# Closing phase of the adaLN minGRU/expert kernel: high half of the last expert result moved to VectorE, and the order of norm-3, attention and gating work on ScalarE and TensorE changed

A Trainium2 kernel in raw Bass, reviewed for correctness before it was run.

## The reference

~~~python
import numpy as np
import jax
import jax.numpy as jnp
def _softmax(x, axis=-1):
    return jax.nn.softmax(x, axis=axis)
def _gelu(x):
    return jax.nn.gelu(x, approximate=True)
def _silu(x):
    return jax.nn.silu(x)
def _sigmoid(x):
    return jax.nn.sigmoid(x)
def _layernorm(x, axis=-1, eps=1e-05):
    m = jnp.mean(x, axis=axis, keepdims=True)
    v = jnp.var(x, axis=axis, keepdims=True)
    return (x - m) / jnp.sqrt(v + eps)
def _scatter_add(tgt, idx, src, axis=0):
    return tgt.at[idx].add(src)
def _segment_sum(src, seg, n):
    return jax.ops.segment_sum(src, seg, n)
kernel_name = 'mk_adaln_d1_jaxref_r8_e23a3e'
def setup_inputs(seed: int=0):
    np.random.seed(seed)
    _w = jnp.asarray
    def _L0_attn_setup():
        import jax, jax.numpy as jnp
        import numpy as np
        HID = 128
        EXP = 512
        def _min_gru(x_in, Wz, bz, Wh, bh):
            z = jax.nn.sigmoid(jnp.einsum('bse,ef->bsf', x_in, Wz) + bz)
            h_tilde = jnp.einsum('bse,ef->bsf', x_in, Wh) + bh
            a = 1.0 - z
            b = z * h_tilde
            def combine(c1, c2):
                a1, b1 = c1
                a2, b2 = c2
                return (a2 * a1, a2 * b1 + b2)
            _, h = jax.lax.associative_scan(combine, (a, b), axis=1)
            return h
        key = jax.random.key(seed)
        ks = jax.random.split(key, 11)
        s = lambda fan_in: 1.0 / np.sqrt(fan_in)
        return {'x': jax.random.normal(ks[0], (4, 256, HID), dtype=jnp.float32), 'W1': jax.random.uniform(ks[1], (HID, EXP), jnp.float32, -s(HID), s(HID)), 'b1': jax.random.uniform(ks[2], (EXP,), jnp.float32, -s(HID), s(HID)), 'W2': jax.random.uniform(ks[3], (HID, EXP), jnp.float32, -s(HID), s(HID)), 'b2': jax.random.uniform(ks[4], (EXP,), jnp.float32, -s(HID), s(HID)), 'Wz': jax.random.uniform(ks[5], (EXP, EXP), jnp.float32, -s(EXP), s(EXP)), 'bz': jax.random.uniform(ks[6], (EXP,), jnp.float32, -s(EXP), s(EXP)), 'Wh': jax.random.uniform(ks[7], (EXP, EXP), jnp.float32, -s(EXP), s(EXP)), 'bh': jax.random.uniform(ks[8], (EXP,), jnp.float32, -s(EXP), s(EXP)), 'Wo': jax.random.uniform(ks[9], (EXP, HID), jnp.float32, -s(EXP), s(EXP)), 'bo': jax.random.uniform(ks[10], (HID,), jnp.float32, -s(EXP), s(EXP))}
    _L0_attn_in = _L0_attn_setup()
    def _L0_ffn_setup():
        import jax, jax.numpy as jnp
        import numpy as np
        MICRO_BATCHES = 2
        TOP_K = 2
        LN_EPS = 1e-05
        B, S, D = (4, 512, 128)
        E = 8
        DFF = 4 * D
        def _layernorm(x, g, b):
            mu = jnp.mean(x, axis=-1, keepdims=True)
            var = jnp.mean(jnp.square(x - mu), axis=-1, keepdims=True)
            return (x - mu) * jax.lax.rsqrt(var + LN_EPS) * g + b
        key = jax.random.key(seed)
        ks = jax.random.split(key, 12)
        sd = 1.0 / np.sqrt(D)
        sf = 1.0 / np.sqrt(DFF)
        return {'x': jax.random.normal(ks[0], (B, S, D), dtype=jnp.float32), 'ln_g': jnp.ones((D,), jnp.float32), 'ln_b': jnp.zeros((D,), jnp.float32), 'attn_w': jax.random.normal(ks[1], (D, D), jnp.float32) * sd, 'attn_b': jnp.zeros((D,), jnp.float32), 'gate_w': jax.random.normal(ks[2], (D, E), jnp.float32) * sd, 'w1': jax.random.normal(ks[3], (E, D, DFF), jnp.float32) * sd, 'b1': jnp.zeros((E, DFF), jnp.float32), 'w2': jax.random.normal(ks[4], (E, DFF, D), jnp.float32) * sf, 'b2': jnp.zeros((E, D), jnp.float32), 'next_w': jax.random.normal(ks[5], (D, D), jnp.float32) * sd, 'next_b': jnp.zeros((D,), jnp.float32)}
    _L0_ffn_in = _L0_ffn_setup()
    _L0_c = _w((lambda *s: np.random.randn(*s).astype(np.float32) * 0.05)(4, 128))
    _L0_wmod = _w((lambda *s: np.random.randn(*s).astype(np.float32) * 0.05)(128, 6 * 128) * 128 ** (-0.5))
    _d = {'L0_attn_x': _L0_attn_in['x'], 'L0_attn_W1': _L0_attn_in['W1'], 'L0_attn_b1': _L0_attn_in['b1'], 'L0_attn_W2': _L0_attn_in['W2'], 'L0_attn_b2': _L0_attn_in['b2'], 'L0_attn_Wz': _L0_attn_in['Wz'], 'L0_attn_bz': _L0_attn_in['bz'], 'L0_attn_Wh': _L0_attn_in['Wh'], 'L0_attn_bh': _L0_attn_in['bh'], 'L0_attn_Wo': _L0_attn_in['Wo'], 'L0_attn_bo': _L0_attn_in['bo'], 'L0_ffn_ln_g': _L0_ffn_in['ln_g'], 'L0_ffn_ln_b': _L0_ffn_in['ln_b'], 'L0_ffn_attn_w': _L0_ffn_in['attn_w'], 'L0_ffn_attn_b': _L0_ffn_in['attn_b'], 'L0_ffn_gate_w': _L0_ffn_in['gate_w'], 'L0_ffn_w1': _L0_ffn_in['w1'], 'L0_ffn_b1': _L0_ffn_in['b1'], 'L0_ffn_w2': _L0_ffn_in['w2'], 'L0_ffn_b2': _L0_ffn_in['b2'], 'L0_ffn_next_w': _L0_ffn_in['next_w'], 'L0_ffn_next_b': _L0_ffn_in['next_b'], 'L0_c': _L0_c, 'L0_wmod': _L0_wmod}
    _x0 = _d['L0_attn_x']
    _d['L0_attn_x'] = jax.random.normal(jax.random.fold_in(jax.random.key(seed), 1), (4, 1024, 128), dtype=_x0.dtype)
    del _x0
    return _d
def reference(L0_attn_x, L0_attn_W1, L0_attn_b1, L0_attn_W2, L0_attn_b2, L0_attn_Wz, L0_attn_bz, L0_attn_Wh, L0_attn_bh, L0_attn_Wo, L0_attn_bo, L0_ffn_ln_g, L0_ffn_ln_b, L0_ffn_attn_w, L0_ffn_attn_b, L0_ffn_gate_w, L0_ffn_w1, L0_ffn_b1, L0_ffn_w2, L0_ffn_b2, L0_ffn_next_w, L0_ffn_next_b, L0_c, L0_wmod):
    def _L0_attn_ref(x, W1, b1, W2, b2, Wz, bz, Wh, bh, Wo, bo):
        import jax, jax.numpy as jnp
        import numpy as np
        HID = 128
        EXP = 512
        def _min_gru(x_in, Wz, bz, Wh, bh):
            z = jax.nn.sigmoid(jnp.einsum('bse,ef->bsf', x_in, Wz) + bz)
            h_tilde = jnp.einsum('bse,ef->bsf', x_in, Wh) + bh
            a = 1.0 - z
            b = z * h_tilde
            def combine(c1, c2):
                a1, b1 = c1
                a2, b2 = c2
                return (a2 * a1, a2 * b1 + b2)
            _, h = jax.lax.associative_scan(combine, (a, b), axis=1)
            return h
        x_in = jax.nn.silu(jnp.einsum('bsd,de->bse', x, W1) + b1)
        x_skip = jax.nn.silu(jnp.einsum('bsd,de->bse', x, W2) + b2)
        h = _min_gru(x_in, Wz, bz, Wh, bh)
        return jnp.einsum('bse,ed->bsd', x_skip + h, Wo) + bo
    def _L0_ffn_ref(x, ln_g, ln_b, attn_w, attn_b, gate_w, w1, b1, w2, b2, next_w, next_b):
        import jax, jax.numpy as jnp
        import numpy as np
        MICRO_BATCHES = 2
        TOP_K = 2
        LN_EPS = 1e-05
        B, S, D = (4, 512, 128)
        E = 8
        DFF = 4 * D
        def _layernorm(x, g, b):
            mu = jnp.mean(x, axis=-1, keepdims=True)
            var = jnp.mean(jnp.square(x - mu), axis=-1, keepdims=True)
            return (x - mu) * jax.lax.rsqrt(var + LN_EPS) * g + b
        Bx, Sx, Dx = x.shape
        N = Bx * Sx
        x_flat = x.reshape(N, Dx)
        x_attn = _layernorm(x_flat, ln_g, ln_b) @ attn_w + attn_b + x_flat
        logits = x_attn @ gate_w
        _ = jax.lax.top_k(logits, TOP_K)
        tpe = N // (MICRO_BATCHES * E)
        g = x_attn.reshape(MICRO_BATCHES, E, tpe, Dx)
        h = jax.nn.gelu(jnp.einsum('metd,edf->metf', g, w1) + b1[None, :, None, :], approximate=False)
        y = jnp.einsum('metf,efd->metd', h, w2) + b2[None, :, None, :]
        out = jax.nn.gelu(y @ next_w + next_b, approximate=False)
        return out.reshape(Bx, Sx, Dx)
    x = L0_attn_x
    mod = (_silu(L0_c) @ L0_wmod).reshape(L0_c.shape[0], 6, 1, -1)
    sa, ca, ga, sb, cb, gb = (mod[:, 0], mod[:, 1], mod[:, 2], mod[:, 3], mod[:, 4], mod[:, 5])
    ga = (2 * (ga >= 0) - 1) * jnp.maximum(jnp.abs(ga), 0.25)
    gb = (2 * (gb >= 0) - 1) * jnp.maximum(jnp.abs(gb), 0.25)
    h = _layernorm(x, axis=-1) * (1 + ca) + sa
    x = x + ga * _L0_attn_ref(h, L0_attn_W1, L0_attn_b1, L0_attn_W2, L0_attn_b2, L0_attn_Wz, L0_attn_bz, L0_attn_Wh, L0_attn_bh, L0_attn_Wo, L0_attn_bo)
    h = _layernorm(x, axis=-1) * (1 + cb) + sb
    x = x + gb * _L0_ffn_ref(h, L0_ffn_ln_g, L0_ffn_ln_b, L0_ffn_attn_w, L0_ffn_attn_b, L0_ffn_gate_w, L0_ffn_w1, L0_ffn_b1, L0_ffn_w2, L0_ffn_b2, L0_ffn_next_w, L0_ffn_next_b)
    return x
_drawn_inputs = setup_inputs
def setup_inputs(seed=0):
    import zlib
    import numpy as np
    out = dict(_drawn_inputs(seed))
    spreads = {'L0_ffn_ln_g': (1.0, 0.6),
     'L0_ffn_ln_b': (0.0, 0.671),
     'L0_ffn_attn_b': (0.0, 0.724),
     'L0_ffn_b1': (0.0, 0.682),
     'L0_ffn_b2': (0.0, 0.487),
     'L0_ffn_next_b': (0.0, 0.449)}
    factors = {'L0_attn_W1': 3.833,
     'L0_attn_b1': 8.0,
     'L0_attn_b2': 8.0,
     'L0_attn_Wz': 8.0,
     'L0_attn_bz': 35.841,
     'L0_attn_Wh': 3.456,
     'L0_attn_bh': 8.0,
     'L0_attn_bo': 7.965}
    for name, (base, spread) in spreads.items():
        noise = np.random.default_rng([zlib.crc32(name.encode()), seed]).standard_normal(out[name].shape)
        drawn = base * np.exp(spread * noise) if base else spread * noise
        out[name] = jnp.asarray(drawn.astype(out[name].dtype))
    for name, factor in factors.items():
        out[name] = (out[name] * factor).astype(out[name].dtype)
    return out
~~~

## The kernel before

This version passed the check below.

Parts that the change does not touch are left out, as marked.

~~~python
from contextlib import ExitStack
import concourse.bass as bass
from concourse import mybir
F32 = mybir.dt.float32
F16 = mybir.dt.float16
ALU = mybir.AluOpType
ACT = mybir.ActivationFunctionType
P = 128
WSCALE = 64.0
UNSCALE = 1.0 / WSCALE
EPS = 1e-5
def adaln_mingru_experts(nc, x, W1, b1, W2, b2, Wz, bz, Wh, bh, Wo, bo, ln_g, ln_b, attn_w, attn_b,
                         ew1, eb1, ew2, eb2, next_w, next_b, cond, wmod, out):
    B, S, D = x.shape
    EXP = W1.shape[1]
    E = ew1.shape[0]
    J = EXP // P
    HALVES = 2
    CHUNKS = E
    SPAN = B * S // (HALVES * CHUNKS)
    TILES = HALVES * SPAN // P
    N = HALVES * SPAN
    PER_SEQ = S // SPAN
    assert D == P and N == 512 and ew1.shape[2] == EXP and CHUNKS % PER_SEQ == 0 and B == 4
    R_B1, R_B2, R_BZ, R_BH = 0, J, 2 * J, 3 * J
    R_BO = 4 * J
    R_G, R_LB, R_AB, R_NB = R_BO + 1, R_BO + 2, R_BO + 3, R_BO + 4
    R_EB2 = R_BO + 5
    R_EB1 = R_EB2 + E
    ROWS = R_EB1 + E * J
    T_SCALE1, T_SHIFT1, T_GATE1, T_GATE1_BO, T_GATE2 = range(5)
    TABLES = 5
# ... lines 33 to 37 left out
    with ExitStack() as ctx:
        def sb(name, shape, dt=F32):
            return ctx.enter_context(nc.sbuf_tensor(name, shape, dt))
        def sem(name):
            return ctx.enter_context(nc.semaphore(name))
        def bank(name):
            return ctx.enter_context(nc.psum_tensor(name, [P, N], F32))
# ... lines 45 to 110 left out
        s_wz_hi, s_rows_ready = sem("s_wz_hi"), sem("s_rows_ready")
        s_w_hi, s_w_lo = sem("s_w_hi"), sem("s_w_lo")
        s_stats = {n: sem(f"s_stats{n}") for n in (1, 2, 3)}
        s_mv = {n: sem(f"s_mv{n}") for n in (1, 2, 3)}
        s_var = {n: sem(f"s_var{n}") for n in (1, 2, 3)}
        s_rstd = {n: sem(f"s_rstd{n}") for n in (1, 2, 3)}
        s_n1, s_u2, s_h2, s_n3 = sem("s_n1"), sem("s_u2"), sem("s_h2"), sem("s_n3")
        s_passed = sem("s_passed")
        s_n1T_psum, s_xm, s_xm_lo = sem("s_n1T_psum"), sem("s_xm"), sem("s_xm_lo")
        s_xin_psum, s_xin, s_xin_hi, s_xin_lo = sem("s_xin_psum"), sem("s_xin"), sem("s_xin_hi"), sem("s_xin_lo")
        s_skip_psum, s_skip = sem("s_skip_psum"), sem("s_skip")
        s_z_psum, s_z = sem("s_z_psum"), sem("s_z")
        s_h_psum, s_b, s_scan, s_carry = sem("s_h_psum"), sem("s_b"), sem("s_scan"), sem("s_carry")
        s_sum, s_s_hi, s_s = sem("s_sum"), sem("s_s_hi"), sem("s_s")
        s_e_hi, s_e_lo = sem("s_e_hi"), sem("s_e_lo")
        s_o_psum, s_oT, s_oT_psum, s_x1 = sem("s_o_psum"), sem("s_oT"), sem("s_oT_psum"), sem("s_x1")
        s_h2T_psum, s_h2T, s_n3T_psum, s_n3T, s_n3T_lo = (
            sem("s_h2T_psum"), sem("s_h2T"), sem("s_n3T_psum"), sem("s_n3T"), sem("s_n3T_lo"))
        s_attn_psum, s_xa, s_xa_hi, s_xa_lo = sem("s_attn_psum"), sem("s_xa"), sem("s_xa_hi"), sem("s_xa_lo")
        s_up_psum, s_up, s_up_lo = sem("s_up_psum"), sem("s_up"), sem("s_up_lo")
        s_dn_psum, s_y, s_y_lo = sem("s_dn_psum"), sem("s_y"), sem("s_y_lo")
        s_up_closing, s_up_hi_closing = sem("s_up_closing"), sem("s_up_hi_closing")
        s_up_lo_dve, s_up_lo_pool = sem("s_up_lo_dve"), sem("s_up_lo_pool")
        s_next_psum, s_g, s_gated, s_out_psum, s_out = (
            sem("s_next_psum"), sem("s_g"), sem("s_gated"), sem("s_out_psum"), sem("s_out"))
        W_ORDER = [("w1", w1, 1), ("w2", w2, 1)] + [("wz", wz, J), ("wh", wh, J), ("wo", wo, 1), ("wa", wa, 1), ("wn", wn, 1)]
        LO_BEFORE, HI_BEFORE, n, m = {}, {}, 0, 0
        for name, _, blocks in W_ORDER:
            LO_BEFORE[name], HI_BEFORE[name] = n, m
            n += blocks
            m += 0 if name == "wz" else blocks
        ROW_LOADS = 11
        def table_col(which, half, c):
            return table[:, bass.ds(which * HALVES * CHUNKS + half * CHUNKS + c, 1)]
        def row_tile(t, half, c):
            return t[:].rearrange("p b d -> p (b d)")[:, bass.ds((c // PER_SEQ + 2 * half) * D, D)]
        def x_tiles(c, i=0, count=TILES):
            return x_all[:].rearrange("p c t d -> p (c t d)")[:, bass.ds(c * (TILES * D) + i * D, count * D)]
        def carry_cols(c, j, half, count):
            return carry[:, bass.ds((c + c // PER_SEQ) * (2 * J) + 2 * j + half, count)]
        def weight_blocks(w, blocks):
            flat = [t[:].rearrange("p b n -> p (b n)") for t in w]
            width = flat[0].shape[1] // blocks
            return [[t[:, i * width:(i + 1) * width] for t in flat] for i in range(blocks)]
        def run_steps(eng, step):
            step(0, mid=False, last=False)
            step(1, mid=True, last=False)
            with eng.Fori(2, CHUNKS - 1) as k:
                step(k, mid=True, last=True)
            step(CHUNKS - 1, mid=True, last=True, final=True)
        L = CHUNKS - 1
        PARTS = (0, 1)
        def section(part):
            if part is None:
                return range(TILES), slice(0, N), 0
# ... lines 166 to 169 left out
        POOL_PLANES = range(1, J, 2)
        DVE_PLANES = range(0, J, 2)
        block = ctx.enter_context(nc.Block())
        @block.sync
        def _(sp):
# ... lines 175 to 182 left out
            for at, v in ((R_B1, b1), (R_B2, b2), (R_BZ, bz), (R_BH, bh), (R_BO, bo), (R_G, ln_g), (R_LB, ln_b),
                          (R_AB, attn_b), (R_NB, next_b)):
                count = v.shape[0] // P
                sp.dma_start(param_rows[at:at + count, :], rows(v)).then_inc(s_rows, 16)
            sp.dma_start(param_rows[R_EB2:R_EB2 + E, :], eb2).then_inc(s_rows, 16)
            sp.dma_start(param_rows[R_EB1:R_EB1 + E * J, :], eb1.rearrange("e (j n) -> (e j) n", n=P)).then_inc(s_rows, 16)
            sp.dma_start(w2[0][:, 0], W2).then_inc(s_raw["w2"], 16)
# ... lines 190 to 203 left out
            def store(u):
                for half in range(HALVES):
                    sp.wait_ge(s_out, u + 1 + (half if isinstance(u, int) and u == L else 0))
                    rows_out = x_tiles(u, half * TILES // 2, TILES // 2).rearrange("p (t d) -> p t d", d=D)
                    sp.dma_start(out_rows[half, u], rows_out).then_inc(s_stored, 16)
# ... lines 209 to 216 left out
        def _(pool):
# ... lines 218 to 242 left out
            def closing():
                rsqrt(2, L)
                pool.wait_ge(s_y, 2 * L)
                nc.gpsimd.tensor_tensor(y_lo[:], y[:], y_hi[:], ALU.subtract).then_inc(s_y_lo, 1)
                rsqrt(3, L)
                for part in PARTS:
# ... lines 249 to 256 left out
            for raw, hi, _ in weight_blocks(wz, J):
                nc.gpsimd.tensor_scalar(hi, raw, WSCALE, 1.0, ALU.mult, ALU.mult).then_inc(s_wz_hi, 1)
            run_steps(pool, step)
            closing()
        @block.scalar
        def _(act):
            act.wait_ge(s_cond_psum, 1)
            nc.scalar.activation(silu_c[:], bank_E[:, 0:B], ACT.Silu).then_inc(s_silu_c, 1)
            def split_hi(names):
                for name, w, blocks in W_ORDER:
                    if name in names:
                        act.wait_ge(s_raw[name], 16)
                        for raw, hi, _ in weight_blocks(w, blocks):
                            nc.scalar.activation(hi, raw, ACT.Copy, scale=WSCALE).then_inc(s_w_hi, 1)
            def modulate(c, first=False):
                act.wait_ge(s_n1T_psum, c + 1)
                if not first:
                    act.wait_ge(s_xm_lo, c)
                    act.wait_ge(s_skip_psum, J * c)
                for dst in (xm, xm_hi):
                    for half in range(HALVES):
                        cols = slice(half * SPAN, (half + 1) * SPAN)
                        nc.scalar.activation(dst[:, cols], bank_B[1][:, cols], ACT.Identity,
                                             scale=table_col(T_SCALE1, half, c),
                                             bias=table_col(T_SHIFT1, half, c)).then_inc(s_xm, 1)
            def expert_result(u, product, part=None):
                _, cols, p = section(part)
                act.wait_ge(s_dn_psum, u + p + 1)
                for dst in (y, y_hi):
                    nc.scalar.activation(dst[:, cols], product[:, cols], ACT.Identity, scale=UNSCALE,
                                         bias=col[:, bass.ds(R_EB2 + u, 1)]).then_inc(s_y, 1)
            def gated_mix(t, later):
                if later:
                    act.wait_ge(s_oT_psum, t)
                act.wait_ge(s_o_psum, t + 1)
                for half in range(HALVES):
                    cols = slice(half * SPAN, (half + 1) * SPAN)
                    nc.scalar.activation(oT[:, cols], bank_D[:, cols], ACT.Identity,
                                         scale=table_col(T_GATE1, half, t),
                                         bias=table_col(T_GATE1_BO, half, t)).then_inc(s_oT, 1)
            def turned_h2(t, later):
                act.wait_ge(s_h2T_psum, t + 1)
                if later:
                    act.wait_ge(s_xa, t)
                nc.scalar.activation(h2T[:], bank_E[:], ACT.Identity, bias=col[:, R_AB:R_AB + 1]).then_inc(s_h2T, 1)
            def turned_n3(t, later, n3T_bank, part=None):
                _, cols, p = section(part)
                act.wait_ge(s_n3T_psum, t + p + 1)
                if later and p == 0:
                    act.wait_ge(s_n3T_lo, t)
                    act.wait_ge(s_attn_psum, t)
                for dst in (n3T, n3T_hi):
                    nc.scalar.activation(dst[:, cols], n3T_bank[:, cols], ACT.Identity, scale=col[:, R_G:R_G + 1],
                                         bias=col[:, R_LB:R_LB + 1]).then_inc(s_n3T, 1)
            def next_gelu(u, product, part=None):
                _, cols, p = section(part)
                act.wait_ge(s_next_psum, u + p + 1)
                nc.scalar.activation(g[:, cols], product[:, cols], ACT.Gelu, scale=UNSCALE,
                                     bias=col[:, R_NB:R_NB + 1]).then_inc(s_g, 1)
            def step(k, mid, last, final=False):
                t, u = k - 1, k - 2
                for j in range(J):
# ... lines 319 to 321 left out
                    nc.scalar.activation(xin[:, j], bank_AB[j][:], ACT.Silu, scale=UNSCALE,
                                         bias=col[:, R_B1 + j:R_B1 + j + 1]).then_inc(s_xin, 1)
                if last:
                    expert_result(u, bank_D)
                for j in range(J):
# ... lines 327 to 329 left out
                    nc.scalar.activation(skip[:, j], bank_AB[j][:], ACT.Silu, scale=UNSCALE,
                                         bias=col[:, R_B2 + j:R_B2 + j + 1]).then_inc(s_skip, 1)
                if not mid:
                    split_hi(("wh",))
# ... lines 334 to 337 left out
                for j in range(J):
# ... lines 339 to 341 left out
                    nc.scalar.activation(z[:, j], bank_B[j % 2][:], ACT.Sigmoid, scale=UNSCALE,
                                         bias=col[:, R_BZ + j:R_BZ + j + 1]).then_inc(s_z, 1)
                    nc.scalar.activation(a[:, j], bank_B[j % 2][:], ACT.Sigmoid, scale=-UNSCALE,
                                         bias=minus_bz[:, j:j + 1]).then_inc(s_z, 1)
# ... lines 346 to 366 left out
                nc.scalar.activation(s_hi[:, j], s32[:, j % 2], ACT.Copy).then_inc(s_s_hi, 1)
            def expanded(t, j, later):
                act.wait_ge(s_up_psum, J * t + j + 1)
                if later:
                    act.wait_ge(s_up_lo, J * (t - 1) + j + 1)
                    act.wait_ge(s_dn_psum, t)
                for dst in (up, up_hi):
                    nc.scalar.activation(dst[:, j], bank_AB[j][:], ACT.Gelu, scale=UNSCALE,
                                         bias=col[:, bass.ds(R_EB1 + J * t + j, 1)]).then_inc(s_up, 1)
            def gate2(u):
                act.wait_ge(s_g, u + 1)
                for half in range(HALVES):
                    cols = slice(half * SPAN, (half + 1) * SPAN)
                    nc.scalar.activation(gated[:, cols], g[:, cols], ACT.Identity,
                                         scale=table_col(T_GATE2, half, u)).then_inc(s_gated, 1)
            def closing():
                gated_mix(L, True)
                for j in range(J // 2, J):
                    expanded(L - 1, j, True)
                expert_result(L - 1, bank_C[1])
                turned_h2(L, True)
                next_gelu(L - 1, bank_C[1])
                act.wait_ge(s_out, L - 1)
                gate2(L - 1)
                for part in PARTS:
                    turned_n3(L, True, bank_n3T[part], part)
                act.wait_ge(s_up_lo, J * L)
                act.wait_ge(s_dn_psum, L)
                for part in PARTS:
                    _, cols, p = section(part)
                    for j in range(J):
                        act.wait_ge(s_up_psum, J * (L + p) + 2 * (j // 2) + 2)
                        nc.scalar.activation(up[:, j, cols], bank_up[part][j // 2][:, (j % 2) * SPAN:(j % 2 + 1) * SPAN],
                                             ACT.Gelu, scale=UNSCALE,
                                             bias=col[:, R_EB1 + J * L + j:R_EB1 + J * L + j + 1]).then_inc(s_up_closing, 1)
                for part in PARTS:
                    expert_result(L, bank_prod[part], part)
                for part in PARTS:
                    next_gelu(L, bank_prod[part], part)
            split_hi(("w1",))
            act.wait_ge(s_table1, PER_SEQ)
            modulate(0, first=True)
            split_hi(("w2",))
            act.wait_ge(s_cols, 3)
            run_steps(act, step)
            closing()
        @block.vector
        def _(dve):
# ... lines 415 to 419 left out
            def norm_stats(n, c, tile):
# ... lines 421 to 425 left out
                dve.wait_ge(s_mv[n], TILES * (c + 1))
                nc.vector.tensor_scalar(var_eps[n][:], mean_var[n][:, :, 1], EPS, None, ALU.add).then_inc(s_var[n], 1)
            def norm1(c, first=False):
                norm_stats(1, c, lambda i: x_tiles(c, i, 1))
                if first:
                    dve.wait_ge(s_silu_c, 1)
                    for b in range(B):
                        nc.vector.tensor_scalar(silu_c_wide[:, b], ones[:], silu_c[:, b:b + 1], None,
                                                ALU.mult).then_inc(s_wide, 1)
                dve.wait_ge(s_rstd[1], c + 1)
                if not first:
                    dve.wait_ge(s_n1T_psum, c)
                for i in range(TILES):
                    nc.vector.tensor_scalar(n1[:, i], x_tiles(c, i, 1), mean_var[1][:, i, 0:1], rstd[1][:, i:i + 1],
                                            ALU.subtract, ALU.mult).then_inc(s_n1, 1)
            def modulated_low(c):
                dve.wait_ge(s_xm, 4 * (c + 1))
# ... lines 443 to 453 left out
            def split_expert(t, which):
                w, loaded = ((eup, s_eup_raw), (edn, s_edn_raw))[which]
                raw, hi, lo = weight_blocks(w, 1)[0]
                dve.wait_ge(loaded, 16 * (t + 1))
                nc.vector.tensor_scalar(hi, raw, WSCALE, None, ALU.mult).then_inc(s_e_hi, 1)
                dve.wait_ge(s_e_hi, 2 * t + which + 1)
                nc.vector.scalar_tensor_tensor(out=lo, in0=raw, scalar=WSCALE, in1=hi, op0=ALU.mult,
# ... lines 461 to 468 left out
            def driven(k, j, mid):
# ... lines 470 to 473 left out
                nc.vector.scalar_tensor_tensor(out=bb[:, j % 2], in0=bank_C[j % 2][:], scalar=bh_scaled[:, j:j + 1],
                                               in1=z[:, j], op0=ALU.add, op1=ALU.mult).then_inc(s_b, 1)
            def scanned(k, j, mid):
                dve.wait_ge(s_b, J * k + j + 1)
                if mid:
                    dve.wait_ge(s_carry, J * (k - 1) + j + 1)
                for half in range(HALVES):
                    cols = slice(half * SPAN, (half + 1) * SPAN)
                    nc.vector.tensor_tensor_scan(hs[:, j % 2, cols], a[:, j, cols], bb[:, j % 2, cols],
                                                 carry_cols(k, j, half, 1), ALU.mult, ALU.add).then_inc(s_scan, 1)
            def summed(k, j, mid):
                dve.wait_ge(s_scan, 2 * (J * k + j + 1))
# ... lines 486 to 488 left out
                nc.vector.scalar_tensor_tensor(out=s32[:, j % 2], in0=hs[:, j % 2], scalar=UNSCALE, in1=skip[:, j],
                                               op0=ALU.mult, op1=ALU.add).then_inc(s_sum, 1)
            def mixed(k, j, mid):
                summed(k, j, mid)
# ... lines 493 to 498 left out
            def last_mixed(k):
# ... lines 500 to 503 left out
                for half, cols in enumerate(halves):
                    dve.wait_ge(s_scan, 2 * done + half + 1)
                    nc.vector.scalar_tensor_tensor(out=s32[:, j % 2, cols], in0=hs[:, j % 2, cols], scalar=UNSCALE,
                                                   in1=skip[:, j, cols], op0=ALU.mult, op1=ALU.add).then_inc(s_sum, 1)
                dve.wait_ge(s_s, done)
                for half, cols in enumerate(halves):
                    dve.wait_ge(s_sum, done + half + 1)
                    nc.vector.tensor_copy(s_hi[:, j, cols], s32[:, j % 2, cols]).then_inc(s_s_hi, 1)
                for half, cols in enumerate(halves):
                    dve.wait_ge(s_s_hi, done + half + 1)
                    nc.vector.tensor_tensor(s_lo[:, j, cols], s32[:, j % 2, cols], s_hi[:, j, cols],
                                            ALU.subtract).then_inc(s_s, 1)
            def residual1(t, psum, part=None):
                tiles, cols, p = section(part)
                x_part = x_tiles(t, tiles.start, len(tiles))
                dve.wait_ge(s_oT_psum, t + p + 1)
                nc.vector.tensor_tensor(x_part, psum[:, cols], x_part, ALU.add).then_inc(s_x1, 1)
            def centred(t, parts=1):
                dve.wait_ge(s_x1, t + parts).then_inc(s_passed, 1)
                norm_stats(2, t, lambda i: x_tiles(t, i, 1))
                for i in range(TILES):
                    nc.vector.scalar_tensor_tensor(out=u2[:, i], in0=x_tiles(t, i, 1), scalar=mean_var[2][:, i, 0:1],
                                                   in1=row_tile(scale2_rows, i // 2, t), op0=ALU.subtract,
                                                   op1=ALU.mult).then_inc(s_u2, 1)
            def modulated2(t):
                dve.wait_ge(s_rstd[2], t + 1)
                for i in range(TILES):
                    dve.wait_ge(s_u2, TILES * t + i + 1)
                    nc.vector.scalar_tensor_tensor(out=h2[:, i], in0=u2[:, i], scalar=rstd[2][:, i:i + 1],
                                                   in1=row_tile(shift2_rows, i // 2, t), op0=ALU.mult,
                                                   op1=ALU.add).then_inc(s_h2, 1)
                dve.wait_ge(s_h2, TILES * (t + 1))
                norm_stats(3, t, lambda i: h2[:, i])
            def normalised3(t):
                dve.wait_ge(s_rstd[3], t + 1)
                for i in range(TILES):
                    nc.vector.tensor_scalar(n3[:, i], h2[:, i], mean_var[3][:, i, 0:1], rstd[3][:, i:i + 1],
                                            ALU.subtract, ALU.mult).then_inc(s_n3, 1)
            def norm3_low(t, part=None):
                _, cols, p = section(part)
                dve.wait_ge(s_n3T, 2 * (t + p + 1))
                nc.vector.tensor_tensor(n3T_lo[:, cols], n3T[:, cols], n3T_hi[:, cols], ALU.subtract).then_inc(s_n3T_lo, 1)
            def attended(t, product, part=None):
                _, cols, p = section(part)
                dve.wait_ge(s_attn_psum, t + p + 1)
                dve.wait_ge(s_h2T, t + 1)
                nc.vector.scalar_tensor_tensor(out=xa[:, cols], in0=product[:, cols], scalar=UNSCALE, in1=h2T[:, cols],
                                               op0=ALU.mult, op1=ALU.add).then_inc(s_xa, 1)
                dve.wait_ge(s_xa, t + p + 1)
                nc.vector.tensor_copy(xa_hi[:, cols], xa[:, cols]).then_inc(s_xa_hi, 1)
                dve.wait_ge(s_xa_hi, t + p + 1)
                nc.vector.tensor_tensor(xa_lo[:, cols], xa[:, cols], xa_hi[:, cols], ALU.subtract).then_inc(s_xa_lo, 1)
            def result_low(u, part=None):
                _, cols, p = section(part)
                dve.wait_ge(s_y, 2 * (u + p + 1))
                nc.vector.tensor_tensor(y_lo[:, cols], y[:, cols], y_hi[:, cols], ALU.subtract).then_inc(s_y_lo, 1)
            def gate2(u, halves=range(HALVES)):
                for half in halves:
                    cols = slice(half * SPAN, (half + 1) * SPAN)
                    nc.vector.tensor_scalar(gated[:, cols], g[:, cols], table_col(T_GATE2, half, u), None,
                                            ALU.mult).then_inc(s_gated, 1)
            def residual2(u, psum, part=None):
                tiles, cols, p = section(part)
                x_part = x_tiles(u, tiles.start, len(tiles))
                dve.wait_ge(s_out_psum, u + p + 1)
                nc.vector.tensor_tensor(x_part, psum[:, cols], x_part, ALU.add).then_inc(s_out, 1)
            def gates_and_rows():
                after_setup(nc.vector.memset(carry[:], 0.0))
                after_setup(nc.vector.scalar_tensor_tensor(out=magnitude[:], in0=mod[:], scalar=-1.0, in1=mod[:],
                                                           op0=ALU.mult, op1=ALU.max))
                after_setup(nc.vector.tensor_scalar(magnitude[:], magnitude[:], 0.25, None, ALU.max))
                after_setup(nc.vector.tensor_scalar(sign[:], mod[:], 0.0, 2.0, ALU.is_ge, ALU.mult))
                after_setup(nc.vector.scalar_tensor_tensor(out=sign[:], in0=sign[:], scalar=-1.0, in1=magnitude[:],
                                                           op0=ALU.add, op1=ALU.mult))
                after_setup(nc.vector.tensor_scalar(per_seq[:, T_GATE1], sign[:, 2], UNSCALE, None, ALU.mult))
                after_setup(nc.vector.tensor_scalar(per_seq[:, T_GATE1_BO], sign[:, 2], col[:, R_BO:R_BO + 1], None,
                                                    ALU.mult))
                after_setup(nc.vector.tensor_copy(per_seq[:, T_GATE2], sign[:, 5]))
                expand(T_GATE1, 3, s_tables)
                dve.wait_ge(s_mod_rows_psum, 1)
                for b in range(B):
                    both = bank_C[b // 2][:, (b % 2) * 2 * D:(b % 2 + 1) * 2 * D]
                    nc.vector.tensor_copy(shift2_rows[:, b], both[:, 0:D]).then_inc(s_rows_ready, 1)
                    nc.vector.tensor_scalar(scale2_rows[:, b], both[:, D:2 * D], 1.0, None, ALU.add).then_inc(s_rows_ready, 1)
            def step(k, mid, last, final=False):
                t, u = k - 1, k - 2
# ... lines 590 to 597 left out
                if mid:
                    if last:
                        dve.wait_ge(s_dn_psum, t)
                    else:
                        dve.wait_ge(s_rows_ready, 2 * B)
# ... lines 603 to 651 left out
            def closing():
                residual2(L - 2, bank_E)
                for part in PARTS:
                    residual1(L, bank_turn[part], part)
                centred(L, parts=len(PARTS))
                modulated2(L)
                dve.wait_ge(s_up_psum, J * L)
                split_expert(L, 0)
                normalised3(L)
                dve.wait_ge(s_dn_psum, L)
                split_expert(L, 1)
                for part in PARTS:
                    norm3_low(L, part)
                for part in PARTS:
                    attended(L, bank_prod[part], part)
                for part in PARTS:
                    _, cols, p = section(part)
                    for j in range(J):
                        dve.wait_ge(s_up_closing, J * p + j + 1)
                        nc.vector.tensor_copy(up_hi[:, j, cols], up[:, j, cols]).then_inc(s_up_hi_closing, 1)
                        if j - 1 in DVE_PLANES:
                            up_low(part, j - 1)
                for part in PARTS:
                    result_low(L, part)
                    if part == 0:
                        residual2(L - 1, bank_C[1])
                for part in PARTS:
                    dve.wait_ge(s_g, L + part + 1)
                    gate2(L, (part,))
                for part in PARTS:
                    residual2(L, bank_turn[part], part)
            def up_low(part, j):
                cols = section(part)[1]
                dve.wait_ge(s_up_hi_closing, J * part + j + 1)
                nc.vector.tensor_tensor(up_lo[:, j, cols], up[:, j, cols], up_hi[:, j, cols],
                                        ALU.subtract).then_inc(s_up_lo_dve, 1)
            def expand(first_table, count, signal):
                wide = table[:].rearrange("p (t b r) -> p t b r", t=TABLES, r=PER_SEQ)
                for r in range(PER_SEQ):
                    nc.vector.tensor_copy(wide[:, first_table:first_table + count, :, r],
                                          per_seq[:, first_table:first_table + count]).then_inc(signal, 1)
            after_setup(nc.vector.memset(ones[:], 1.0))
            dve.wait_ge(s_x0_in, 16 * HALVES)
            norm1(0, first=True)
            split_lo(("w1",))
            dve.wait_ge(s_mod_psum, 1)
            mod_psum = bank_D[:, 0:6 * B].rearrange("p (m b) -> p m b", m=6)
            nc.vector.tensor_scalar(per_seq[:, T_SCALE1], mod_psum[:, 1], 1.0, None, ALU.add).then_inc(s_setup, 1)
            nc.vector.tensor_copy(per_seq[:, T_SHIFT1], mod_psum[:, 0]).then_inc(s_setup, 1)
            setup[0] += 2
            after_setup(nc.vector.tensor_copy(mod[:], mod_psum))
            expand(T_SCALE1, 2, s_table1)
            dve.wait_ge(s_cols_psum, 1)
            nc.vector.tensor_copy(col[:], bank_E[:, P:P + ROWS]).then_inc(s_cols, 1)
            dve.wait_ge(s_cols, 1)
            nc.vector.tensor_scalar(bh_scaled[:], col[:, R_BH:R_BH + J], WSCALE, None, ALU.mult).then_inc(s_cols, 1)
            nc.vector.tensor_scalar(minus_bz[:], col[:, R_BZ:R_BZ + J], -1.0, None, ALU.mult).then_inc(s_cols, 1)
            modulated_low(0)
            split_lo(("w2", "wz"))
# ... lines 711 to 713 left out
        def _(pe):
            def product(psum, parts, w, w_cols, block=0, first=True, final=True):
                (v_hi, v_lo), (_, w_hi, w_lo) = parts, w
                nc.tensor.matmul(psum, w_hi[:, block, w_cols], v_hi, start=first, stop=False)
                nc.tensor.matmul(psum, w_hi[:, block, w_cols], v_lo, start=False, stop=False)
                return nc.tensor.matmul(psum, w_lo[:, block, w_cols], v_hi, start=False, stop=final)
            def plane(j):
                return slice(j * P, (j + 1) * P)
            def turn(psum, src, part=None):
                for i in section(part)[0]:
                    last = nc.tensor.transpose(psum[:, i * P:(i + 1) * P], src(i), ident[:])
# ... lines 725 to 752 left out
            def output_projection(t, halved=False):
                for i in range(J):
                    pe.wait_ge(s_s, J * t + i + 1 + (1 if halved and i == J - 1 else 0))
                    mm = product(bank_D[:], (s_hi[:, i], s_lo[:, i]), wo, slice(0, D), i, i == 0, i == J - 1)
                mm.then_inc(s_o_psum, 1)
            def turn_h2(t):
                pe.wait_ge(s_h2, TILES * (t + 1))
                turn(bank_E, lambda i: h2[:, i]).then_inc(s_h2T_psum, 1)
            def turn_n3(t, psum, part=None):
                pe.wait_ge(s_n3, TILES * t + section(part)[0].stop)
                turn(psum, lambda i: n3[:, i], part).then_inc(s_n3T_psum, 1)
            def attention_product(t, psum, part=None):
                _, cols, p = section(part)
                pe.wait_ge(s_n3T_lo, t + p + 1)
                product(psum[:, cols], (n3T_hi[:, cols], n3T_lo[:, cols]), wa, slice(0, D)).then_inc(s_attn_psum, 1)
            def next_product(u, psum, part=None):
                _, cols, p = section(part)
                pe.wait_ge(s_y_lo, u + p + 1)
                product(psum[:, cols], (y_hi[:, cols], y_lo[:, cols]), wn, slice(0, D)).then_inc(s_next_psum, 1)
            def expert_down(t, psum, planes=range(J)):
                pe.wait_ge(s_e_lo, 2 * t + 2)
                for i in planes:
                    pe.wait_ge(s_up_lo, J * t + i + 1)
                    mm = product(psum[:], (up_hi[:, i], up_lo[:, i]), edn, slice(0, D), i, i == 0, i == J - 1)
                return mm
            def last_expert_down(psum, part):
                cols = section(part)[1]
                pe.wait_ge(s_e_lo, 2 * L + 2)
                for i in range(J):
# ... lines 782 to 784 left out
                    mm = product(psum[:, cols], (up_hi[:, i, cols], up_lo[:, i, cols]), edn, slice(0, D), i, i == 0,
                                 i == J - 1)
                mm.then_inc(s_dn_psum, 1)
            def turn_gated(u, psum, part=None):
                pe.wait_ge(s_gated, 2 * u + (2 if part is None else part + 1))
                turn(psum, lambda i: gated[:, i * P:(i + 1) * P], part).then_inc(s_out_psum, 1)
            def step(k, mid, last, final=False):
                t, u = k - 1, k - 2
# ... lines 793 to 808 left out
                if mid:
                    if not last:
                        pe.wait_ge(s_w_lo, LO_BEFORE["wn"] + 1)
                    else:
                        pe.wait_ge(s_y, 2 * t)
                    output_projection(t)
                gate_plane(k, 0, mid, last)
# ... lines 816 to 847 left out
                if not final:
                    hidden_plane(k, 3, mid)
                    if last:
                        pe.wait_ge(s_h2T, t + 1)
                        turn_gated(u, bank_E)
                    if mid:
                        if last:
                            pe.wait_ge(s_g, u + 1)
                        expert_down(t, bank_D).then_inc(s_dn_psum, 1)
            def closing():
                pe.wait_ge(s_g, L - 1)
                output_projection(L, halved=True)
                pe.wait_ge(s_h2T, L)
                turn_gated(L - 2, bank_E)
                pe.wait_ge(s_b, J * (L + 1))
                expert_down(L - 1, bank_C[1], range(J // 2))
                pe.wait_ge(s_out, L - 1)
                for part in PARTS:
                    pe.wait_ge(s_oT, 2 * L + part + 1)
                    turn(bank_turn[part], lambda i: oT[:, i * P:(i + 1) * P], part).then_inc(s_oT_psum, 1)
                expert_down(L - 1, bank_C[1], range(J // 2, J)).then_inc(s_dn_psum, 1)
                turn_h2(L)
                next_product(L - 1, bank_C[1])
                for part in PARTS:
                    turn_n3(L, bank_n3T[part], part)
                turn_gated(L - 1, bank_C[1])
                for part in PARTS:
                    attention_product(L, bank_prod[part], part)
                for part in PARTS:
                    _, cols, p = section(part)
                    pe.wait_ge(s_xa_lo, L + p + 1)
                    pe.wait_ge(s_e_lo, 2 * L + 1)
                    for j in range(J):
                        product(bank_up[part][j // 2][:, (j % 2) * SPAN:(j % 2 + 1) * SPAN],
                                (xa_hi[:, cols], xa_lo[:, cols]), eup, plane(j)).then_inc(s_up_psum, 1)
                for part in PARTS:
                    last_expert_down(bank_prod[part], part)
                for part in PARTS:
                    next_product(L, bank_prod[part], part)
                for part in PARTS:
                    turn_gated(L, bank_turn[part], part)
            pe.wait_ge(s_ident, 1)
            pe.wait_ge(s_cond, 16)
            nc.tensor.transpose(bank_E[:, 0:B], cond_rows[:], ident[0:B, 0:B]).then_inc(s_cond_psum, 1)
            pe.wait_ge(s_silu_c, 1)
            pe.wait_ge(s_wmod, 16)
            for m in range(6):
                mm = nc.tensor.matmul(bank_D[:, m * B:(m + 1) * B], wmod_sb[:, m * D:(m + 1) * D], silu_c[:],
                                      start=True, stop=True)
            mm.then_inc(s_mod_psum, 1)
            transpose_n1(0, first=True)
            pe.wait_ge(s_wide, B)
            for b in range(B):
# ... lines 901 to 907 left out
_INS = ["L0_attn_x", "L0_attn_W1", "L0_attn_b1", "L0_attn_W2", "L0_attn_b2", "L0_attn_Wz", "L0_attn_bz", "L0_attn_Wh",
        "L0_attn_bh", "L0_attn_Wo", "L0_attn_bo", "L0_ffn_ln_g", "L0_ffn_ln_b", "L0_ffn_attn_w", "L0_ffn_attn_b",
        "L0_ffn_w1", "L0_ffn_b1", "L0_ffn_w2", "L0_ffn_b2", "L0_ffn_next_w", "L0_ffn_next_b", "L0_c", "L0_wmod"]
_OUTS = [((4, 1024, 128), "float32")]
def kernel(**inputs):
# ... lines 913 to 918 left out
    for name in _INS:
        a = _np.ascontiguousarray(inputs[name])
        arrays[f"in_{name}_dram"] = a
        args.append(nc.dram_tensor(f"in_{name}_dram", a.shape, _mybir.dt.from_np(a.dtype), kind="ExternalInput").ap())
    for i, (shape, dtype) in enumerate(_OUTS):
        dt = _mybir.dt.from_np(_np.dtype(dtype))
        args.append(nc.dram_tensor(f"out_{i}_dram", shape, dt, kind="ExternalOutput").ap())
# ... lines 926 to 930 left out
~~~

## The change

The change shortens the drain after the last chunk. For the two parts of the last expert result, ScalarE now produces only the float32 `y`, while VectorE produces the fp16 `y_hi` straight from the same product and then subtracts to get `y_lo`. ScalarE also handles the last chunk's turned norm-3 before the previous chunk's GELU and gate. TensorE correspondingly issues the attention products before it turns the previous chunk's gated result, so the longer dependency chain starts sooner.

~~~diff
--- before.py
+++ after.py
@@ -128,8 +128,9 @@
             sem("s_h2T_psum"), sem("s_h2T"), sem("s_n3T_psum"), sem("s_n3T"), sem("s_n3T_lo"))
         s_attn_psum, s_xa, s_xa_hi, s_xa_lo = sem("s_attn_psum"), sem("s_xa"), sem("s_xa_hi"), sem("s_xa_lo")
         s_up_psum, s_up, s_up_lo = sem("s_up_psum"), sem("s_up"), sem("s_up_lo")
         s_dn_psum, s_y, s_y_lo = sem("s_dn_psum"), sem("s_y"), sem("s_y_lo")
+        s_y_hi_closing = sem("s_y_hi_closing")
         s_up_closing, s_up_hi_closing = sem("s_up_closing"), sem("s_up_hi_closing")
         s_up_lo_dve, s_up_lo_pool = sem("s_up_lo_dve"), sem("s_up_lo_pool")
         s_next_psum, s_g, s_gated, s_out_psum, s_out = (
             sem("s_next_psum"), sem("s_g"), sem("s_gated"), sem("s_out_psum"), sem("s_out"))
@@ -281,9 +282,9 @@
                                              bias=table_col(T_SHIFT1, half, c)).then_inc(s_xm, 1)
             def expert_result(u, product, part=None):
                 _, cols, p = section(part)
                 act.wait_ge(s_dn_psum, u + p + 1)
-                for dst in (y, y_hi):
+                for dst in (y, y_hi) if part is None else (y,):
                     nc.scalar.activation(dst[:, cols], product[:, cols], ACT.Identity, scale=UNSCALE,
                                          bias=col[:, bass.ds(R_EB2 + u, 1)]).then_inc(s_y, 1)
             def gated_mix(t, later):
                 if later:
@@ -384,13 +385,13 @@
                 for j in range(J // 2, J):
                     expanded(L - 1, j, True)
                 expert_result(L - 1, bank_C[1])
                 turned_h2(L, True)
+                for part in PARTS:
+                    turned_n3(L, True, bank_n3T[part], part)
                 next_gelu(L - 1, bank_C[1])
                 act.wait_ge(s_out, L - 1)
                 gate2(L - 1)
-                for part in PARTS:
-                    turned_n3(L, True, bank_n3T[part], part)
                 act.wait_ge(s_up_lo, J * L)
                 act.wait_ge(s_dn_psum, L)
                 for part in PARTS:
                     _, cols, p = section(part)
@@ -552,11 +553,17 @@
                 dve.wait_ge(s_xa, t + p + 1)
                 nc.vector.tensor_copy(xa_hi[:, cols], xa[:, cols]).then_inc(s_xa_hi, 1)
                 dve.wait_ge(s_xa_hi, t + p + 1)
                 nc.vector.tensor_tensor(xa_lo[:, cols], xa[:, cols], xa_hi[:, cols], ALU.subtract).then_inc(s_xa_lo, 1)
+            def result_high(psum, part):
+                _, cols, p = section(part)
+                dve.wait_ge(s_dn_psum, L + p + 1)
+                nc.vector.tensor_scalar(y_hi[:, cols], psum[:, cols], UNSCALE, col[:, R_EB2 + L:R_EB2 + L + 1],
+                                        ALU.mult, ALU.add).then_inc(s_y_hi_closing, 1)
+                dve.wait_ge(s_y_hi_closing, p + 1)
             def result_low(u, part=None):
                 _, cols, p = section(part)
-                dve.wait_ge(s_y, 2 * (u + p + 1))
+                dve.wait_ge(s_y, 2 * (u + 1) if part is None else 2 * u + p + 1)
                 nc.vector.tensor_tensor(y_lo[:, cols], y[:, cols], y_hi[:, cols], ALU.subtract).then_inc(s_y_lo, 1)
             def gate2(u, halves=range(HALVES)):
                 for half in halves:
                     cols = slice(half * SPAN, (half + 1) * SPAN)
@@ -671,8 +678,9 @@
                         nc.vector.tensor_copy(up_hi[:, j, cols], up[:, j, cols]).then_inc(s_up_hi_closing, 1)
                         if j - 1 in DVE_PLANES:
                             up_low(part, j - 1)
                 for part in PARTS:
+                    result_high(bank_prod[part], part)
                     result_low(L, part)
                     if part == 0:
                         residual2(L - 1, bank_C[1])
                 for part in PARTS:
@@ -869,11 +877,11 @@
                 turn_h2(L)
                 next_product(L - 1, bank_C[1])
                 for part in PARTS:
                     turn_n3(L, bank_n3T[part], part)
+                for part in PARTS:
+                    attention_product(L, bank_prod[part], part)
                 turn_gated(L - 1, bank_C[1])
-                for part in PARTS:
-                    attention_product(L, bank_prod[part], part)
                 for part in PARTS:
                     _, cols, p = section(part)
                     pe.wait_ge(s_xa_lo, L + p + 1)
                     pe.wait_ge(s_e_lo, 2 * L + 1)
~~~

## The check

The check is the build for the chip, then a run in the instruction-level simulator with its race detector on. The run must end, and the outputs must be finite and agree with the reference within bounds. The ways it can end:

A. it passes
B. a data race: two accesses to the same memory (SBUF, PSUM or DRAM) that nothing orders, a PSUM bank conflict among them
C. a semaphore race: a wait that different increments can meet, or an increment or clear that is not ordered with a wait and can change what the wait sees
D. deadlock or hang: instructions wait on each other for ever, whether the build finds the cycle, the simulator stops, or the run times out
E. NaN or inf turns up in an output or on the way
F. wrong values: finite, but they differ from the reference by more than the check allows
G. a read of memory that was never written or still holds another tile's data, or an access out of bounds
H. the build refuses the kernel: no space, an operand or instruction that the hardware rules do not allow, or a check of the builder such as low-precision accumulation
I. the chip stops the program with an error

## The review, before the run

Here J = 4, CHUNKS = 8, L = 7, SPAN = 256.

**`bank_prod[part]`, least trusted.** `last_expert_down` writes it and raises `s_dn_psum` to 8 for part 0 and 9 for part 1. It now has two readers.
- ScalarE in `expert_result` does `act.wait_ge(s_dn_psum, u + p + 1)` and reads `product[:, cols]` into `y`.
- VectorE in `result_high` does `dve.wait_ge(s_dn_psum, L + p + 1)` and reads `psum[:, cols]` into `y_hi`.

Both waits are met by the same increment. Neither engine waits for the other's read before its own: VectorE awaits `s_y` only in `result_low`, after its PSUM read has been issued. So two engines can read the same bank, same 128 partitions and same 256 columns together.

As plain data, two reads are harmless. As bank access they are not. The Trainium skill's "PSUM — Partial Sum Buffer" says that ScalarE and VectorE on one bank and quadrant at once collide even when both only read, and that the readers mostly get wrong data.

In the code shown, the old version gives each product a single reading engine. `y`/`y_hi`, `n3T`/`n3T_hi` and `xm`/`xm_hi` were each two ScalarE reads, and `attended` makes `xa_hi` from SBUF. The closing GELU waits for `2 * (j // 2) + 2` planes, so both halves of a bank are written before it is read. That is bank-level care. This is the first visible cross-engine pair left unordered. The open point is whether the detector counts read against read.

**Counts.**
- `s_y` is 14 after `expert_result(L - 1)`, then 15 and 16. `result_low` waits for `2 * u + p + 1` = 15 and 16. The unsplit form still waits for 2(u + 1).
- `s_y_hi_closing` reaches 1 and 2, and VectorE waits for p + 1 before it reads its own `y_hi`.
- `s_y_lo` reaches 8 and 9, which `next_product(L, ...)` awaits.

**Reuse of `y`, `y_hi`, `y_lo`.** GpSimd's subtraction for L-1 and `next_product(L - 1)` must be finished first. TensorE waited for `s_y_lo` >= 7 before that product and issues it ahead of `last_expert_down`. `s_dn_psum` >= 8 therefore covers both. Safe.

**`next_product(L)` overwriting `bank_prod`.** It waits for `s_y_lo`, which follows both PSUM reads. Safe.

**Reordered ScalarE and TensorE work.**
- `turned_n3` needs `turn_n3`, which needs `next_product(L - 1)` and `s_n3`. Neither needs the delayed GELU or gate.
- `attention_product` needs `s_n3T_lo`, which follows the earlier `turned_n3`.
- `turn_gated(L - 1)` needs `s_gated` = 14 from ScalarE's `gate2`, which follows a product already issued, both `turned_n3` parts and `s_out` >= L - 1, none of which needs `turn_gated(L - 1)`. No cycle.

**Lost gate ordering.** TensorE no longer waits for `s_gated` before the attention products. The bank assignments are not shown. However, `bank_C[1]` must keep the L-1 output until the late `residual2(L - 1, bank_C[1])`, so `bank_prod` could not include it even in the old order. ScalarE's reads in `gated_mix` and `turned_h2` precede `turned_n3`, hence `s_n3T_lo`.

**`g` and `gated`.** `next_gelu(L)` waits for `s_next_psum` from `next_product(L)`, which TensorE issues after `turn_gated(L - 1)` has waited for `s_gated` from `gate2(L - 1)` on ScalarE. VectorE's `gate2(L)` waits for `s_g`, which follows `next_product(L)`, which TensorE issues after `turn_gated(L - 1)`. Safe.

**Operands and numerics.** The new `tensor_scalar` mixes an immediate with a [P, 1] column, which is a usual form. Column `R_EB2 + L` is loaded. A last-bit difference between the engines' affine results is absorbed by `y_lo = y - y_hi`. One more semaphore is no concern.

The fix would be to make `y_hi` from `y` in SBUF, or to have VectorE wait for `s_y` before its PSUM read.

Chances: A 37%, B 55%, C 2%, D 2%, E 0.5%, F 1%, G 0.5%, H 1.5%, I 0.5%.

Forecast: B

## The result

The version failed with a data race.

~~~text
PsumBankConflict: PSUM bank conflict (core 0): Activation READ(bank_D) and the earlier DVE READ(bank_D) both use PSUM bank 6, partitions 0-31, and nothing orders them: the earlier instruction is DVE instruction #761 and engine Activation is only synchronized with DVE instructions through #754. Two engines may not access one 2048-byte PSUM bank within the same 32-partition quadrant at the same time, reads included and whether or not their bytes overlap (here partitions 0-127 on DVE and 0-127 on Activation): the bank is one single-ported RAM per partition and the hardware does not arbitrate. On trn2 the NEFF runs to completion and NRT reports TRAINIUM_NC_ERROR_TYPE_PSUM_COLLISION (NRT_EXEC_COMPLETED_WITH_ERR, code 1004), a colliding read can return corrupted data and a colliding Activation or DVE write is mostly dropped; measured for every pairing of a PE write, an Activation read or write and a DVE read or write in one block, clean across quadrants and across banks. Order the two with a semaphore wait, or put them on different banks. (neuron-cc's scheduler fences such pairs, in a pass concourse does not run; Tile serializes the accesses to each PSUM bank.)
Prior Instruction I-1774 : DVE TensorScalarPtr wait:S[s_dn_psum]>=8 out=[dt.float16@y_hi_set:[[512, 128], [1, 256]]] in=[dt.float32@bank_D_set:[[512, 128], [1, 256]], 0.015625, dt.float32@col_set+28:[[61, 128], [1, 1]]] op0=AluOpType.mult reverse0=False op1=AluOpType.add reverse1=False apply_transpose=False is_tensor_scalar_addr=False is_scalar_tensor_tensor=False is_tensor_tensor_scan=False negate_second_output=False  update:S[s_y_hi_closing]++1
Current Instruction I-775 : ACT Activation wait:S[s_dn_psum]>=8 out=[dt.float32@y_set:[[512, 128], [1, 256]]] in=[dt.float32@bank_D_set:[[512, 128], [1, 256]], dt.float32@col_set+28:[[61, 128], [1, 1]], 0.015625, 0] func=ActivationFunctionType.Identity  update:S[s_y]++1
~~~

## The repair

A later version passed the same check. Against the failing version:

~~~diff
--- before.py
+++ after.py
@@ -123,19 +123,18 @@
         s_h_psum, s_b, s_scan, s_carry = sem("s_h_psum"), sem("s_b"), sem("s_scan"), sem("s_carry")
         s_sum, s_s_hi, s_s = sem("s_sum"), sem("s_s_hi"), sem("s_s")
         s_e_hi, s_e_lo = sem("s_e_hi"), sem("s_e_lo")
         s_o_psum, s_oT, s_oT_psum, s_x1 = sem("s_o_psum"), sem("s_oT"), sem("s_oT_psum"), sem("s_x1")
         s_h2T_psum, s_h2T, s_n3T_psum, s_n3T, s_n3T_lo = (
             sem("s_h2T_psum"), sem("s_h2T"), sem("s_n3T_psum"), sem("s_n3T"), sem("s_n3T_lo"))
         s_attn_psum, s_xa, s_xa_hi, s_xa_lo = sem("s_attn_psum"), sem("s_xa"), sem("s_xa_hi"), sem("s_xa_lo")
         s_up_psum, s_up, s_up_lo = sem("s_up_psum"), sem("s_up"), sem("s_up_lo")
         s_dn_psum, s_y, s_y_lo = sem("s_dn_psum"), sem("s_y"), sem("s_y_lo")
-        s_y_hi_closing = sem("s_y_hi_closing")
         s_up_closing, s_up_hi_closing = sem("s_up_closing"), sem("s_up_hi_closing")
         s_up_lo_dve, s_up_lo_pool = sem("s_up_lo_dve"), sem("s_up_lo_pool")
         s_next_psum, s_g, s_gated, s_out_psum, s_out = (
             sem("s_next_psum"), sem("s_g"), sem("s_gated"), sem("s_out_psum"), sem("s_out"))
         W_ORDER = [("w1", w1, 1), ("w2", w2, 1)] + [("wz", wz, J), ("wh", wh, J), ("wo", wo, 1), ("wa", wa, 1), ("wn", wn, 1)]
         LO_BEFORE, HI_BEFORE, n, m = {}, {}, 0, 0
         for name, _, blocks in W_ORDER:
             LO_BEFORE[name], HI_BEFORE[name] = n, m
             n += blocks
@@ -277,19 +276,19 @@
                 for dst in (xm, xm_hi):
                     for half in range(HALVES):
                         cols = slice(half * SPAN, (half + 1) * SPAN)
                         nc.scalar.activation(dst[:, cols], bank_B[1][:, cols], ACT.Identity,
                                              scale=table_col(T_SCALE1, half, c),
                                              bias=table_col(T_SHIFT1, half, c)).then_inc(s_xm, 1)
             def expert_result(u, product, part=None):
                 _, cols, p = section(part)
                 act.wait_ge(s_dn_psum, u + p + 1)
-                for dst in (y, y_hi) if part is None else (y,):
+                for dst in (y, y_hi):
                     nc.scalar.activation(dst[:, cols], product[:, cols], ACT.Identity, scale=UNSCALE,
                                          bias=col[:, bass.ds(R_EB2 + u, 1)]).then_inc(s_y, 1)
             def gated_mix(t, later):
                 if later:
                     act.wait_ge(s_oT_psum, t)
                 act.wait_ge(s_o_psum, t + 1)
                 for half in range(HALVES):
                     cols = slice(half * SPAN, (half + 1) * SPAN)
                     nc.scalar.activation(oT[:, cols], bank_D[:, cols], ACT.Identity,
@@ -548,27 +547,21 @@
                 _, cols, p = section(part)
                 dve.wait_ge(s_attn_psum, t + p + 1)
                 dve.wait_ge(s_h2T, t + 1)
                 nc.vector.scalar_tensor_tensor(out=xa[:, cols], in0=product[:, cols], scalar=UNSCALE, in1=h2T[:, cols],
                                                op0=ALU.mult, op1=ALU.add).then_inc(s_xa, 1)
                 dve.wait_ge(s_xa, t + p + 1)
                 nc.vector.tensor_copy(xa_hi[:, cols], xa[:, cols]).then_inc(s_xa_hi, 1)
                 dve.wait_ge(s_xa_hi, t + p + 1)
                 nc.vector.tensor_tensor(xa_lo[:, cols], xa[:, cols], xa_hi[:, cols], ALU.subtract).then_inc(s_xa_lo, 1)
-            def result_high(psum, part):
-                _, cols, p = section(part)
-                dve.wait_ge(s_dn_psum, L + p + 1)
-                nc.vector.tensor_scalar(y_hi[:, cols], psum[:, cols], UNSCALE, col[:, R_EB2 + L:R_EB2 + L + 1],
-                                        ALU.mult, ALU.add).then_inc(s_y_hi_closing, 1)
-                dve.wait_ge(s_y_hi_closing, p + 1)
             def result_low(u, part=None):
                 _, cols, p = section(part)
-                dve.wait_ge(s_y, 2 * (u + 1) if part is None else 2 * u + p + 1)
+                dve.wait_ge(s_y, 2 * (u + p + 1))
                 nc.vector.tensor_tensor(y_lo[:, cols], y[:, cols], y_hi[:, cols], ALU.subtract).then_inc(s_y_lo, 1)
             def gate2(u, halves=range(HALVES)):
                 for half in halves:
                     cols = slice(half * SPAN, (half + 1) * SPAN)
                     nc.vector.tensor_scalar(gated[:, cols], g[:, cols], table_col(T_GATE2, half, u), None,
                                             ALU.mult).then_inc(s_gated, 1)
             def residual2(u, psum, part=None):
                 tiles, cols, p = section(part)
                 x_part = x_tiles(u, tiles.start, len(tiles))
@@ -673,19 +666,18 @@
                     attended(L, bank_prod[part], part)
                 for part in PARTS:
                     _, cols, p = section(part)
                     for j in range(J):
                         dve.wait_ge(s_up_closing, J * p + j + 1)
                         nc.vector.tensor_copy(up_hi[:, j, cols], up[:, j, cols]).then_inc(s_up_hi_closing, 1)
                         if j - 1 in DVE_PLANES:
                             up_low(part, j - 1)
                 for part in PARTS:
-                    result_high(bank_prod[part], part)
                     result_low(L, part)
                     if part == 0:
                         residual2(L - 1, bank_C[1])
                 for part in PARTS:
                     dve.wait_ge(s_g, L + part + 1)
                     gate2(L, (part,))
                 for part in PARTS:
                     residual2(L, bank_turn[part], part)
             def up_low(part, j):
~~~

## Which parts matter

Each of these was run through the same check:

- only the part of the repair at lines 286 to 286 (from `for dst in (y, y_hi) if part is None else (y,):`) of the failing version: failed with a data race, as before
- only the part of the repair at lines 682 to 682 (from `result_high(bank_prod[part], part)`) of the failing version: passed the check

## Why

**The fault.** The change gave one PSUM product two reading engines and put no order between them. Two lines make the pair:

- ScalarE, in `expert_result`, still reads the product into `y` under `for dst in (y, y_hi) if part is None else (y,):`. Its wait is `act.wait_ge(s_dn_psum, u + p + 1)`.
- VectorE now reads the same product into `y_hi`, because `closing` calls `result_high(bank_prod[part], part)`. Its wait is `dve.wait_ge(s_dn_psum, L + p + 1)`.

For part 0 both waits are 7 + 0 + 1 = 8, and the tool prints `wait:S[s_dn_psum]>=8` on both instructions. One increment by TensorE therefore releases both engines. The message shows that the product lies in `bank_D`, PSUM bank 6. Both instructions read 256 columns on 128 partitions. The bias column `col_set+28` is R_EB2 + L = 21 + 7, which identifies the last expert's result.

VectorE does wait for that ScalarE read, but first in `result_low`, through `s_y`, after its own PSUM read. Before its own read, ScalarE waits for nothing that follows VectorE's read.

The tool's numbers fit this. In `closing`, each part of the `up_hi` loop issues four copies and two `up_low` subtractions, six VectorE instructions if each wait is folded into its instruction. If `result_high` for part 0 is #761, part 1's six are #755 to #760, and #754 is the last of part 0. That is as far as `s_dn_psum` >= 8 would order ScalarE behind VectorE. The waits inside `last_expert_down` are left out, so this is a fit and not a proof.

**What the repair does.** It removes `result_high` and its call, and lets ScalarE write both `y` and `y_hi` again. The product then has one reading engine, so the conflict is gone and not merely hidden. `result_low` returns to `2 * (u + p + 1)`, that is 16 and 18, because each part again raises `s_y` twice.

**What the runs of parts decide.**

- Restoring only the `for dst in (y, y_hi)` line left VectorE's read in place and still failed with a data race. That line alone is no cure. It would also add a second writer of `y_hi`.
- Removing only the call `result_high(bank_prod[part], part)` passed. The conflict therefore needs VectorE's read of the product.

That second version is not a good kernel, although it passed. By the code, nothing writes `y_hi` for the last chunk, so it keeps the values from `expert_result(L - 1, ...)`. `y_lo` becomes `y` minus a stale `y_hi`, so the two still sum to `y` up to the rounding of `y_lo`. The low part is no longer small, and `product` leaves out the low-times-low term. Passing then suggests only that the loss stays inside the bounds; its size was not measured. The full repair restores the proper split.

**What has nothing to do with it.** The repair keeps the earlier `turned_n3` on ScalarE and the earlier `attention_product` on TensorE, and it passed. The declaration of `s_y_hi_closing` is bookkeeping.

**Not settled.** Part 1 has the same unordered pair at count 9, but the run stopped at part 0. Keeping `result_high` and making VectorE wait for `s_y` >= `2 * L + p + 1` before its PSUM read would order the reads; not run.

## On a chip

It can do harm on trn2: the Trainium skill's "PSUM — Partial Sum Buffer" reports that simultaneous ScalarE and VectorE reads of one bank and quadrant raise PSUM_COLLISION (status 1004) and mostly return wrong data, and the tool message agrees. Here that could corrupt `y` or `y_hi`. Whether the two reads overlap in time in this kernel is not shown; they share their release at `s_dn_psum` >= 8, but either engine may arrive later because of its own earlier work.

## The review in hindsight

The forecast was right, and so was the cause. The deciding step was to list every reader of `bank_prod[part]`, note that "Both waits are met by the same increment", and then see that VectorE awaits `s_y` only after its own read has been issued. It did not stop at "two reads are harmless" as data, but applied the bank rule.

The weak point was the weight of 37% left on a pass, resting on "whether the detector counts read against read". The check covers PSUM bank conflicts as a kind of race, and the skill page counts reads against reads as collisions, so the doubt deserved less.

Of the two fixes it offered, neither was run; the repair that passed gave both conversions back to ScalarE.

## What to carry to other kernels

When work on a PSUM result is split between ScalarE and VectorE, list every reader of the bank as well as every writer, and find the semaphore that orders each pair on different engines. Two waits on the same producer's count can release both readers together and order nothing between them. A wait placed after the second engine's PSUM read comes too late. A version that passes after one call is removed may still use a stale operand, so check who now writes what that call used to write.
